# A change to a kernel

A Trainium2 kernel in raw Bass. Each change is traced through the code before it is run; then its result is given, and at the end why.

## The inputs

The reference program's inputs, by name, type and shape:

~~~text
x: float32 [50000, 64]
src: int32 [25000]
dst: int32 [25000]
edge_attr_4: float32 [25000, 4]
edge_type_32: int32 [25000]
node_vec: float32 [50000]
L0_gnn_weight: float32 [32, 64, 64]
L0_gnn_E_per_rel: int32 [32]
L1_gnn_W: float32 [64, 64]
L1_gnn_gamma: float32 [64]
L1_gnn_beta: float32 [64]
L2_gnn_We_k: float32 [64, 1, 64]
L2_gnn_We_b: float32 [1, 64]
L2_gnn_Ws_k: float32 [64, 64]
L2_gnn_Ws_b: float32 [64]
L2_gnn_Wr_k: float32 [64, 1, 64]
L2_gnn_Wr_b: float32 [1, 64]
L2_gnn_Wa_k: float32 [64, 1]
L2_gnn_Wa_b: float32 [1]
L3_gnn_W: float32 [64, 64]
L3_gnn_We: float32 [3, 64]
L3_gnn_be: float32 [64]
L3_gnn_Wpre: float32 [192, 64]
L3_gnn_bpre: float32 [64]
L3_gnn_Wpost: float32 [832, 64]
L3_gnn_bpost: float32 [64]
L3_gnn_Wih: float32 [64, 192]
L3_gnn_bih: float32 [192]
L3_gnn_Whh: float32 [64, 192]
L3_gnn_bhh: float32 [192]
~~~

## The kernel

This version passes the check below. Parts that the changes do not touch are left out, as marked.

~~~python
from contextlib import ExitStack
import concourse.bass as bass
from concourse import mybir
F32 = mybir.dt.float32
BF16 = mybir.dt.bfloat16
I32 = mybir.dt.int32
ALU = mybir.AluOpType
ACT = mybir.ActivationFunctionType
AX = mybir.AxisListType
P = 128
D = 64
EPS = 1e-5
LIMIT = 1e38
FAR = float(1 << 20)
def gnn_kernel(nc, x, src, dst, attr, etype, node_vec, w0, w1, gamma, beta,
               we_k, we_b, ws_k, ws_b, wr_k, wr_b, wa_k, wa_b,
               w3, w3e, b3e, wpre, bpre, wpost, bpost, wih, bih, whh, bhh, out, debug=None):
    N = x.shape[0]
    E = src.shape[0]
    PAIR = 8 * P
    HALF = PAIR // 2
    NPAIR = -(-E // PAIR)
    EP = NPAIR * PAIR
    RQ = EP // 256
# ... lines 25 to 27 left out
    HIN = 2 * -(-N // 512)
    HP = HIN // 2
    ROUNDS = (NPAIR - 3) // 2
    with ExitStack() as ctx:
        def sb(name, shape, dt=F32):
            return ctx.enter_context(nc.sbuf_tensor(name, shape, dt))
        def dram(name, shape, dt=F32):
            return nc.dram_tensor(name, shape, dt).ap()
        sems = {}
        def sem(name):
            if name not in sems:
                sems[name] = nc.alloc_semaphore(name=name.replace(" ", "_"))
            return sems[name]
        def stage_over():
            nc.clear_and_free_semaphores(list(sems.values()))
            sems.clear()
# ... lines 44 to 56 stand in the diff
        def began(i):
            return not isinstance(i, int) or i >= 0
        src_d = dram("src_d", (EP,), I32)
        dst_d = dram("dst_d", (EP + 2,), I32)
        typ_d = dram("typ_d", (EP,), I32)
        att_d = dram("att_d", (EP, 4))
        same_prev_d = dram("same_prev_d", (EP,), BF16)
        same_next_d = dram("same_next_d", (EP,), BF16)
        thi_d = dram("thi_d", (EP,), BF16)
        tlo_d = dram("tlo_d", (EP,), BF16)
        lim_d = dram("lim_d", (EP,), BF16)
        rcnt_d = dram("rcnt_d", (EP,))
        amp_d = dram("amp_d", (EP,))
# ... lines 70 to 76 stand in the diff
            return t.rearrange("(p c) -> p c", p=p)
        def edge_rows(t, i):
            return t[N:N + EP, :].rearrange("(a p c) d -> p a (c d)", p=P, c=8)[:, bass.ds(i, 1), :] \
                .rearrange("p a c -> p (a c)")
        def node_rows(t, i):
            return t[0:N, :].rearrange("(a p c) d -> p a (c d)", a=NPAIR, p=80)[:, bass.ds(i, 1), :] \
                .rearrange("p a c -> p (a c)")
        ident = sb("ident", [P, P])
        ones = sb("ones", [P, P])
        XD = sb("XD", [P, NPAIR * 512])
# ... lines 87 to 92 stand in the diff
        AB = sb("AB", [P, D])
# ... lines 94 to 100 stand in the diff
        W0S = sb("W0S", [P, 4, 4, D])
        bd = {n: sb("bd_" + n, [P, P]) for n in (
            "sumA", "sumB", "ends", "mmA", "mmB", "xxA", "xxB", "mq", "xq", "u0",
            "z", "r", "in", "hz", "hr", "hn")}
        BEFORE = sb("BEFORE", [P, 8 * P])
        for n, name in enumerate(("w1", "wews", "wr", "we", "wa", "dz", "dr", "din")):
            bd[name] = BEFORE[:, n * P:(n + 1) * P]
        attw = sb("attw", [4, P])
# ... lines 109 to 115 stand in the diff
        SQ = [sb(f"SQ{k}", [P, 8, D]) for k in range(2)]
        H = [sb(f"H{k}", [P, 8, 2, D]) for k in range(2)]
        SM = [sb(f"SM{k}", [P, 4, 8]) for k in range(2)]
        big = [sb(f"big{k}", [P, 1024]) for k in range(8)]
        TY = [sb(f"TY{k}", [P, 2, 1024], BF16) for k in range(2)]
        def bc8(t):
            return t.rearrange("p (c o) -> p c o", o=1).broadcast_to([t.shape[0], 8, D])
        def bcd(t, p=P):
            return t.rearrange("p (o d) -> p o d", o=1).broadcast_to([p, 8, D])
# ... lines 125 to 127 left out
        zeros_i = HH[0:1, 0:4 * (EP - E)].bitcast(I32)
        node_n = HH[0:1, 2400:2400 + EP - E + 1].bitcast(I32)
        minus1 = HH[0:1, 3008:3010].bitcast(I32)
        with nc.Block() as block:
            @block.gpsimd
            def _(pool):
# ... lines 134 to 139 left out
                nc.gpsimd.affine_select(out=ident[:], in_=ident[:], compare_op=ALU.not_equal, fill=1.0,
                                        base=0, pattern=[[-1, P]], channel_multiplier=1)
# ... lines 142 to 183 left out
        CHUNK = 1600
# ... lines 185 to 191 left out
        key, counts, rank = big[4][:, 0:1], big[4][:, 1:2 + EP // CHUNK], big[4][:, 32:33]
# ... lines 193 to 200 left out
        with nc.Block() as block:
# ... lines 202 to 240 left out
            def _(dve):
                with dve.If(dve.value_load(unsorted[0:1, 0:1]) != 0):
# ... lines 243 to 247 left out
                    for h in range(2):
                        with dve.Fori(0, COLS // 2) as c:
# ... lines 250 to 253 left out
                            nc.vector.tensor_reduce(key, mine, AX.X, ALU.add).then_inc(sem("key"), 1)
                            dve.wait_ge(sem("key"), n + 1)
# ... lines 256 to 259 left out
                            for m in range(NC):
                                f = halves[m // (NC // 2)][:, (m % (NC // 2)) * CHUNK:(m % (NC // 2) + 1) * CHUNK]
                                nc.vector.tensor_scalar(compared, f, key, None, ALU.is_lt, ALU.add,
                                                        accum_out=counts[:, 1 + m:2 + m]).then_inc(sem("compared"), 1)
# ... lines 264 to 272 left out
            def _(pool):
                with pool.If(pool.value_load(unsorted[0:1, 0:1]) != 0):
                    nc.gpsimd.memset(earlier, 1.0).then_inc(sem("order mask"), 1)
                    pool.wait_ge(sem("order mask"), 1)
                    nc.gpsimd.affine_select(out=earlier, in_=earlier, compare_op=ALU.is_gt, fill=0.0,
                                            base=0, pattern=[[-1, P]], channel_multiplier=1).then_inc(sem("order mask"), 1)
                    pool.sem_inc(sem("rank free"), 1)
                    pool.wait_ge(sem("records landed"), 32)
                    for h in range(2):
                        with pool.Fori(0, COLS // 2) as c:
# ... lines 283 to 286 left out
                            pool.sem_inc(sem("record turn"), 1)
                            nc.gpsimd.indirect_dma_start(sorted_d, bass.IndirectOffsetOnAxis(ap=rank_i, axis=0), record, None).then_inc(sem("record moved"), 16)
                            pool.wait_ge(sem("record moved"), 16 * n + 16)
                            pool.sem_inc(sem("rank free"), 1)
                    pool.sem_inc(sem("records moved"), 1)
        stage_over()
        NB = NPAIR * 8
        def words(t):
            return t[:].rearrange("p c d -> p (c d)")
        DSTS = words(XG[0])[:, 0:NB].bitcast(I32)
        taken = [0]
        def rl(name, dt=F32, w=256):
            words = w * (2 if dt == BF16 else 4) // 4
            t = XD[0:RQ, taken[0]:taken[0] + words]
            taken[0] += words
            return t if dt == F32 else t.bitcast(dt)
        r_src, r_typ, r_dst, r_prev, r_next = (rl(n, I32) for n in ("r_src", "r_typ", "r_dst", "r_prev", "r_next"))
        r_att = rl("r_att", F32, 1024)
        r_e = rl("r_e", I32)
# ... lines 306 to 312 stand in the diff
        carry_col = sb("carry_col", [RQ, 1])
        nv = big[6][0:125, 0:400]
        nvl = big[7][0:125, 0:400]
        nvs = sb("nvs", [125, 1])
        with nc.Block() as block:
            @block.sync
            def _(sp):
                s = sem("rows loaded")
                for t, d in ((r_src, src_d), (r_typ, typ_d), (r_dst, dst_d[1:EP + 1]), (r_prev, dst_d[0:EP]),
                             (r_next, dst_d[2:EP + 2])):
                    sp.dma_start(t[:], flat(d, RQ)).then_inc(s, 16)
# ... lines 324 to 330 stand in the diff
                sp.dma_start(flat(tlo_d, RQ), r_lo[:]).then_inc(w, 16)
                sp.dma_start(flat(lim_d, RQ), r_lim[:]).then_inc(w, 16)
                sp.wait_ge(sem("components"), 5)
                sp.dma_start(flat(ew_d, RQ), r_ew).then_inc(w, 16)
                for n, t in enumerate((r_c0, r_c1, r_c2, r_one)):
                    sp.dma_start(flat(comp_d[n, :], RQ), t).then_inc(w, 16)
                sp.wait_ge(sem("scalers"), 4)
# ... lines 338 to 344 stand in the diff
            @block.vector
            def _(dve):
                dve.wait_ge(sem("rows loaded"), 96)
                f = sem("flags")
                nc.vector.tensor_tensor(r_sp[:], r_dst[:], r_prev[:], ALU.is_equal).then_inc(f, 1)
# ... lines 350 to 358 stand in the diff
                nc.vector.tensor_scalar(f_last, r_sn[:], -1.0, 1.0, ALU.mult, ALU.add).then_inc(f, 1)
                nc.vector.scalar_tensor_tensor(out=f_sc, in0=r_sn[:], scalar=FAR, in1=r_dst[:],
# ... lines 361 to 407 left out
                def placed(t, half):
                    return t.rearrange("p a (j k h) -> p a j k h", j=2, k=2)[:, :, :, half, :]
                for half in range(2):
# ... lines 411 to 414 left out
                    nc.vector.tensor_copy(placed(RCL[:].rearrange("p (a c) -> p a c", c=8), half), turned(3, half)).then_inc(sem("lists"), 1)
                    nc.vector.tensor_copy(placed(LASTF[:].rearrange("p (a c) -> p a c", c=8), half), turned(4, half)).then_inc(sem("lists"), 1)
# ... lines 417 to 421 left out
            def _(act):
                load_log_exp(act)
                act.wait_ge(sem("node_vec loaded"), 16)
                nc.scalar.activation(nvl, nv, ACT.Ln, bias=1.0, accum_out=nvs[:]).then_inc(sem("logs"), 1)
# ... lines 426 to 428 left out
            def _(pe):
                pe.wait_ge(sem("logs"), 1)
                nc.tensor.matmul(PS[2][:, 0:1], ones[0:125, :], nvs[:], start=True, stop=True).then_inc(sem("log sum"), 1)
                pe.wait_ge(sem("count steps"), 4)
# ... lines 433 to 439 stand in the diff
                    for half in range(2):
                        o = (n % 2) * 256 + half * 100
                        nc.tensor.transpose(PS[3 + n // 2][:, o:o + RQ], t[:, half * P:(half + 1) * P],
                                            ident[0:RQ, 0:RQ]).then_inc(sem("lists turned"), 1)
# ... lines 444 to 489 left out
        loads += [(t_we[:], we_k.rearrange("f h d -> f (h d)")), (t_w3[:], w3), (t_wih[:], wih), (t_whh[:], whh),
# ... lines 491 to 493 left out
                  (col(C_WAB), wa_b.rearrange("(o d) -> o d", o=1).broadcast_to([P, 1]))]
# ... lines 495 to 498 left out
        hi_i, lo_i = words(XG[0])[:, 256:256 + NB].bitcast(I32), words(XG[1])[:, 0:NB].bitcast(I32)
        hi_f, lo_f = words(XG[1])[:, 256:256 + NB], words(XC[0])[:, 0:NB]
        numbers_i = words(XC[0])[:, 256:512].bitcast(I32)
        numbers = words(XC[1])[:, 0:128].bitcast(BF16)
        HOT_LO = [TY[k][:].rearrange("p a (b l) -> p (a b) l", l=256) for k in range(2)]
# ... lines 504 to 542 stand in the diff
                for t, v in loads[1::2]:
                    act.dma_start(t, v).then_inc(sem("weights loaded"), 16)
            @block.tensor
            def _(pe):
                for i in range(NPAIR):
                    pe.wait_ge(sem("hot"), 16 * i + 16)
                    for c in range(8):
                        for a in range(2):
# ... lines 551 to 572 stand in the diff
                nc.tensor.transpose(PS[0][0:D, 64:128], t_w3[:], i64)
                nc.tensor.transpose(PS[0][0:D, 192:196], t_e3[:], ident[0:4, 0:4]).then_inc(sem("products"), 1)
# ... lines 575 to 586 left out
                nc.tensor.matmul(PS[5][:, 0:1], ident[:], t_bias[:, 0:1], start=True, stop=True).then_inc(sem("products"), 1)
# ... lines 588 to 593 left out
            def _(dve):
# ... lines 595 to 603 left out
                for h in range(2):
                    for k in range(4):
                        nc.vector.memset(col(C_G0 + k, h * D, (h + 1) * D), float(2 * k + h)).then_inc(sem("constants"), 1)
                    for m in range(2):
                        nc.vector.memset(col(C_L0 + m, h * D, (h + 1) * D), float(2 * m + h)).then_inc(sem("constants"), 1)
                dve.wait_ge(sem("constants"), 19)
                g = sem("groups")
                nc.vector.tensor_scalar(hi_i, DSTS, 8, None, ALU.logical_shift_right).then_inc(g, 1)
                nc.vector.tensor_scalar(lo_i, DSTS, 255, None, ALU.bitwise_and).then_inc(g, 1)
# ... lines 613 to 618 left out
                for i in range(NPAIR):
                    if i >= 2:
                        dve.wait_ge(sem("counted"), i - 1)
                    for c in range(8):
                        n = 8 * i + c
                        nc.vector.tensor_scalar(HOT_LO[i % 2][:, c, :], numbers, lo_f[:, n:n + 1], None, ALU.is_equal).then_inc(sem("hot"), 1)
                        nc.vector.tensor_scalar(hot_hi(i % 2, c), numbers[:, 0:HIN], hi_f[:, n:n + 1], None, ALU.is_equal).then_inc(sem("hot"), 1)
# ... lines 626 to 662 stand in the diff
                nc.vector.tensor_copy(t_sc[:, 0:1], col(C_EMPTY, 0, D)).then_inc(b, 1)
                dve.wait_ge(b, 2)
# ... lines 665 to 674 left out
                for h in range(2):
                    q = slice(h * D, (h + 1) * D)
# ... lines 677 to 724 left out
        S = sb("S", [P, 512])
        CR = sb("CR", [P, 2])
        MASKED = [[big[2 * h + k // 2][:, (k % 2) * 512:(k % 2 + 1) * 512] for k in range(4)] for h in range(2)]
        CHOSEN = [[big[4 + h][:, m * 512:(m + 1) * 512] for m in range(2)] for h in range(2)]
# ... lines 729 to 733 left out
        def ln_sum(dve, t, k, name, i, bias=False):
            v = t
            if bias:
                nc.vector.tensor_tensor(Y[k][:], t, bcd(CB[:]), ALU.add).then_inc(sem(name + " y"), 1)
                dve.wait_ge(sem(name + " y"), i + 1)
                v = Y[k][:]
            nc.vector.tensor_reduce(SM[k][:, 0, :], v, AX.X, ALU.add).then_inc(sem(name + " sum"), 1)
            dve.wait_ge(sem(name + " sum"), i + 1)
            nc.vector.scalar_tensor_tensor(out=XC[k][:], in0=bc8(SM[k][:, 0, :]), scalar=-1.0 / D, in1=v,
                                           op0=ALU.mult, op1=ALU.add).then_inc(sem(name + " centred"), 1)
        def ln_square(act, k, name, i):
            act.wait_ge(sem(name + " centred"), i + 1)
            nc.scalar.activation(SQ[k][:], XC[k][:], ACT.Square).then_inc(sem(name + " squares"), 1)
# ... lines 747 to 749 left out
        def ln_rstd(act, k, name, i):
            act.wait_ge(sem(name + " var"), i + 1)
            nc.scalar.activation(SM[k][:, 2, :], SM[k][:, 1, :], ACT.Ln, scale=1.0 / D, bias=col(C_EPS)).then_inc(sem(name + " log"), 1)
            act.wait_ge(sem(name + " log"), i + 1)
            nc.scalar.activation(SM[k][:, 3, :], SM[k][:, 2, :], ACT.Exp, scale=-0.5).then_inc(sem(name + " rstd"), 1)
# ... lines 755 to 770 left out
        with nc.Block() as block:
            @block.scalar
            def _(act):
                load_log_exp(act)
                def sources(i, k):
                    nc.scalar.activation(ST[k][:, 0, :], LI[:, bass.ds(i, 1), 0, :].rearrange("p a c -> p (a c)"), ACT.Copy).then_inc(sem("l0 sources"), 1)
# ... lines 777 to 848 left out
            def _(pe):
                def turn(i, k):
                    pe.wait_ge(sem("l0 h"), 2 * i + 2)
                    for h in range(2):
                        for j in range(4):
                            ins = nc.tensor.transpose(PS[h][:, j * P:(j + 1) * P],
                                                      H[k][:, 2 * j + h, :, :].rearrange("p b d -> p (b d)"), ident[:])
                        ins.then_inc(sem("l0 turned"), 1)
                def products(i, h):
                    pe.wait_ge(sem("l0 masked"), 8 * i + 4 * h + 4)
                    for m in range(2):
                        for g in range(4):
                            ins = nc.tensor.matmul(PS[2 + 2 * h + m][:], W0S[:, g, 2 * m:2 * m + 2, :].rearrange("p l o -> p (l o)"),
                                                   MASKED[h][g], start=(g == 0), stop=(g == 3))
                    ins.then_inc(sem("l0 products"), 1)
                def back(i):
                    pe.wait_ge(sem("l0 scanned"), 4 * i + 4)
                    for j in range(4):
                        ins = nc.tensor.transpose(PS[7][:, j * P:(j + 1) * P], S[:, j * P:(j + 1) * P], ident[:])
# ... lines 868 to 870 left out
                def body(i, r, k):
# ... lines 872 to 878 left out
                    for h in range(2):
                        pe.wait_ge(sem("l0 chosen"), 4 * i + 2 * h + 2)
                        for m in range(2):
                            ins = nc.tensor.matmul(PS[6][:], bd[("sumA", "sumB")[h]][:], CHOSEN[h][m],
# ... lines 883 to 887 left out
            def _(dve):
# ... lines 889 to 922 left out
                def body(i, r, k):
                    nk, nr = 1 - k, r + k
# ... lines 925 to 948 left out
        def gather_stage(act, i, k, name):
            nc.scalar.activation(ST[k][:, 0, :], IX[:, bass.ds(i * 8, 8)], ACT.Copy).then_inc(sem(name + " staged"), 1)
        def gather(pool, i, k, name, table):
            pool.wait_ge(sem(name + " staged"), i + 1)
            pool.sem_inc(sem(name + " turn"), 1)
            for c in range(8):
                nc.gpsimd.indirect_dma_start(G[k][:, c, :], None, table, bass.IndirectOffsetOnAxis(ap=ST[k][:, 0, c:c + 1], axis=0)).then_inc(sem(f"{name} landed {k}"), 16)
        def turn_rows(pe, k, i, name, out):
# ... lines 957 to 1009 stand in the diff
                    act.wait_ge(sem("l1 elu"), i + 1)
                    nc.scalar.activation(H2[k], HH[:, bass.ds(i * 512, 512)], ACT.Square).then_inc(sem("l1 squared"), 1)
                rounds(act, body)
            @block.tensor
# ... lines 1014 to 1029 stand in the diff
                    pe.wait_ge(sem("l1 squared"), i + 1)
                    total(PS[5], H2[k], False, last).then_inc(sem("l1 summed"), 1)
# ... lines 1032 to 1053 stand in the diff
                    nc.vector.tensor_tensor(U[k], rows(PS[1][:]), bc8(RCL[:, bass.ds(i * 8, 8)]), ALU.mult).then_inc(sem("l1 u"), 1)
                    if more:
                        ln_out(dve, nk, "l1", i + 1)
# ... lines 1057 to 1060 left out
                    nc.vector.scalar_tensor_tensor(out=HH[:, bass.ds(i * 512, 512)], in0=EX[k], scalar=1.0, in1=RU[k],
                                                   op0=ALU.min, op1=ALU.add).then_inc(sem("l1 elu"), 1)
                rounds(dve, body)
        gb = big[0][:, 0:128]
        bn = big[1][:, 0:64 * 8]
        with nc.Block() as block:
            @block.sync
            def _(sp):
                sp.dma_start(gb[:, 0:D], gamma.rearrange("(o d) -> o d", o=1).broadcast_to([P, D])).then_inc(sem("bn loaded"), 16)
                sp.dma_start(gb[:, D:2 * D], beta.rearrange("(o d) -> o d", o=1).broadcast_to([P, D])).then_inc(sem("bn loaded"), 16)
# ... lines 1071 to 1115 left out
        def spread(name, make_z=False):
            stage_over()
            with nc.Block() as block:
# ... lines 1119 to 1175 left out
                def _(dve):
# ... lines 1177 to 1195 left out
                    def body(i, r, k):
                        nk = 1 - k
# ... lines 1198 to 1232 left out
        SS = big[7][:].rearrange("p (n c) -> p n c", n=2)
        MSG = XG
        with nc.Block() as block:
# ... lines 1236 to 1300 left out
            def _(pe):
# ... lines 1302 to 1314 left out
                def body(i, r, k):
# ... lines 1316 to 1320 left out
                    for j in range(4):
                        ins = nc.tensor.matmul(PS[5][:, 2 * j:2 * j + 2], SS[:, 1, j * P:(j + 1) * P], sel[:], start=True, stop=True)
# ... lines 1323 to 1402 left out
        FF = TY[0][:, 1, :].bitcast(F32)
        DP = 125
# ... lines 1405 to 1419 left out
        with nc.Block() as block:
# ... lines 1421 to 1517 left out
            def _(pe):
                def start(i, k):
                    pe.wait_ge(sem("d h"), i + 1)
                    for j in range(4):
                        ins = nc.tensor.transpose(PS[1][:, j * DP:(j + 1) * DP], hrow(k, j)[0:DP, :], ident[0:DP, 0:DP])
# ... lines 1523 to 1535 left out
                def body(i, n, j):
# ... lines 1537 to 1540 left out
                    for j in range(4):
                        for t in (ND, FD0):
                            ins = nc.tensor.matmul(PS[0][0:DP, j * P:(j + 1) * P], t[:, j * DP:(j + 1) * DP], ident[:],
# ... lines 1544 to 1594 left out
        ZZ = BEFORE
# ... lines 1596 to 1605 left out
        with nc.Block() as block:
# ... lines 1607 to 1722 left out
            def _(pe):
# ... lines 1724 to 1734 left out
                def turn(i, k):
# ... lines 1736 to 1749 left out
                def body(i, r, k):
# ... lines 1751 to 1756 left out
                    for h, c in enumerate(both):
                        nc.tensor.matmul(PS[3][:], bd[("mmA", "mmB")[h]][:], MM[:, c], start=False, stop=False)
                        ins = nc.tensor.matmul(PS[3][:], bd[("xxA", "xxB")[h]][:], S2[:, c], start=False, stop=False)
# ... lines 1760 to 1886 left out
~~~

## The check

Each version is built for the chip and then run in the instruction-level simulator with its race detector on. The run must end, and the outputs must be finite and agree with the reference within bounds. A version can fail by a data race, a semaphore race, a deadlock, NaN or inf, wrong values, a read of memory that it has not written, or a refusal by the build. The simulator fills memory that was never written with NaN and refuses most reads of bytes that still belong to an earlier tile. The race detector takes semaphore waits and drains, with what follows from them, as order. Queue order serves between TensorE's matmuls and transposes, except in the row-tile case below; on another engine it does not order a compute instruction's write after an earlier compute instruction's read, whatever the distance. It also counts as data races, when nothing orders them, two engines on one PSUM bank and 32-partition quadrant, reads included; two matmuls from different row tiles of one tiling mode into one bank and quadrant; and two Pool instructions in which different Q7 cores both read or both write the same 16 partitions, the cores being counted from each operand's start partition. A wait on an engine's compute instruction covers its earlier compute instructions. Most reads of SBUF or PSUM bytes last written under another tensor's name are refused, padding included.

## Change 1, to the kernel above

~~~diff
--- before.py
+++ after.py
@@ -44,13 +44,13 @@
             nc.all_engine_barrier()
         def load_log_exp(act):
             nc.scalar.preload_act_table_set("natural_log_exp_and_others")
-        def rounds(eng, body, first=0, peel=0):
+        def rounds(eng, body, first=0, peel=0, tail=0):
             for i in range(peel):
                 body(i, i // 2, i % 2)
-            with eng.Fori(first // 2, ROUNDS) as r:
+            with eng.Fori(first // 2, ROUNDS - tail // 2) as r:
                 body(2 * r, r, 0)
                 body(2 * r + 1, r, 1)
-            for i in range(2 * ROUNDS, NPAIR):
+            for i in range(2 * ROUNDS - tail, NPAIR):
                 body(i, i // 2, i % 2)
         def exists(i):
             return not isinstance(i, int) or i < NPAIR
@@ -70,7 +70,7 @@
         att_amp_d = dram("att_amp_d", (EP,))
         ew_d = dram("ew_d", (EP,))
         comp_d = dram("comp_d", (4, EP))
-        where_d = dram("where_d", (HIN * 256, 1), I32)
+        slo_d = dram("slo_d", (EP,), BF16)
         ta = dram("ta", (N + EP, D))
         tb = dram("tb", (N + EP, D))
         def flat(t, p):
@@ -87,6 +87,7 @@
         HH = sb("HH", [P, NPAIR * 512])
         LI = sb("LI", [P, NPAIR, 3, 8], I32)
         IX = sb("IX", [P, NPAIR * 8], I32)
+        WHERE = sb("WHERE", [P, 2, 2 * HIN], BF16)
         LASTF = sb("LASTF", [P, NPAIR * 8])
         RCL = sb("RCL", [P, NPAIR * 8])
         CB = sb("CB", [P, D])
@@ -94,7 +95,7 @@
         cols = sb("cols", [P, 32])
         (C_EPS, C_NLIM, C_ATT, C_WEB, C_WAB, C_SGN, C_PRE, C_SPRE, C_POST, C_Z, C_R, C_IN, C_HN,
          C_DZ, C_DR, C_DIN, C_AVG, C_RAVG, C_ONE, C_G0, C_G1, C_G2, C_G3, C_L0, C_L1,
-         C_EMPTY, C_TWO, C_C) = range(28)
+         C_EMPTY, C_TWO, C_C, C_LANE) = range(29)
         def col(n, a=0, b=P):
             return cols[a:b, n:n + 1]
         PS = [ctx.enter_context(nc.psum_tensor(f"ps{n}", [P, 512], F32)) for n in range(8)]
@@ -109,7 +110,6 @@
         sel = sb("sel", [P, 2])
         G = [sb(f"G{k}", [P, 8, D]) for k in range(2)]
         XG = [sb(f"XG{k}", [P, 8, D]) for k in range(2)]
-        MG = [sb(f"MG{k}", [P, 8], I32) for k in range(2)]
         ST = [sb(f"ST{k}", [P, 2, 8], I32) for k in range(2)]
         Y = [sb(f"Y{k}", [P, 8, D]) for k in range(2)]
         XC = [sb(f"XC{k}", [P, 8, D]) for k in range(2)]
@@ -306,7 +306,8 @@
         r_sp, r_sn, r_hi, r_lo, r_lim = (rl(n, BF16) for n in ("r_sp", "r_sn", "r_hi", "r_lo", "r_lim"))
         f_src, f_dst, f_sc, f_cnt, f_last = (big[n][0:RQ, 0:256] for n in range(5))
         r_ef, r_st, r_loc = (big[n][0:RQ, 256:512] for n in range(3))
-        r_hii, r_loi = (rl(n, I32) for n in ("r_hii", "r_loi"))
+        r_hii, r_loi, r_sli = (rl(n, I32) for n in ("r_hii", "r_loi", "r_sli"))
+        r_slo = rl("r_slo", BF16)
         r_rc, r_lg, r_s, r_q, r_rl = (big[n][0:RQ, 512:768] for n in range(5))
         r_ew, r_c0, r_c1, r_c2, r_one = (big[n][0:RQ, 768:1024] for n in range(5))
         carry_row = sb("carry_row", [1, RQ + 1])
@@ -324,7 +325,8 @@
                 sp.dma_start(r_att[:], att_d.rearrange("(p c) d -> p (c d)", p=RQ)).then_inc(s, 16)
                 sp.dma_start(nv, flat(node_vec, 125)).then_inc(sem("node_vec loaded"), 16)
                 w = sem("edge values written")
-                sp.wait_ge(sem("flags"), 10)
+                sp.wait_ge(sem("flags"), 12)
+                sp.dma_start(flat(slo_d, RQ), r_slo[:]).then_inc(w, 16)
                 sp.dma_start(flat(same_prev_d, RQ), r_sp[:]).then_inc(w, 16)
                 sp.dma_start(flat(same_next_d, RQ), r_sn[:]).then_inc(w, 16)
                 sp.dma_start(flat(thi_d, RQ), r_hi[:]).then_inc(w, 16)
@@ -338,7 +340,7 @@
                 sp.dma_start(flat(rcnt_d, RQ), r_rc).then_inc(w, 16)
                 sp.dma_start(flat(amp_d, RQ), r_s).then_inc(w, 16)
                 sp.dma_start(flat(att_amp_d, RQ), r_q).then_inc(w, 16)
-                sp.wait_ge(w, 16 * 13)
+                sp.wait_ge(w, 16 * 14)
             @block.gpsimd
             def _(pool):
                 nc.gpsimd.iota(r_e[:], [[1, 256]], base=0, channel_multiplier=256).then_inc(sem("edge numbers"), 1)
@@ -350,9 +352,11 @@
                 nc.vector.tensor_tensor(r_sn[:], r_dst[:], r_next[:], ALU.is_equal).then_inc(f, 1)
                 nc.vector.tensor_scalar(r_hii[:], r_typ[:], 2, None, ALU.logical_shift_right).then_inc(f, 1)
                 nc.vector.tensor_scalar(r_loi[:], r_typ[:], 3, None, ALU.bitwise_and).then_inc(f, 1)
-                dve.wait_ge(f, 4)
+                nc.vector.tensor_scalar(r_sli[:], r_src[:], 127, None, ALU.bitwise_and).then_inc(f, 1)
+                dve.wait_ge(f, 5)
                 nc.vector.tensor_copy(r_hi[:], r_hii[:]).then_inc(f, 1)
                 nc.vector.tensor_copy(r_lo[:], r_loi[:]).then_inc(f, 1)
+                nc.vector.tensor_copy(r_slo[:], r_sli[:]).then_inc(f, 1)
                 nc.vector.tensor_copy(f_src, r_src[:]).then_inc(f, 1)
                 nc.vector.tensor_copy(f_dst, r_dst[:]).then_inc(f, 1)
                 nc.vector.tensor_scalar(r_lim[:], r_sp[:], 2 * LIMIT, -LIMIT, ALU.mult, ALU.add).then_inc(f, 1)
@@ -433,7 +437,7 @@
                 nc.tensor.transpose(PS[0][0:1, 0:RQ], r_loc[:, 255:256], ident[0:RQ, 0:RQ]).then_inc(sem("carry turned"), 1)
                 pe.wait_ge(sem("count steps"), 7)
                 nc.tensor.transpose(PS[1][0:RQ, 0:1], carry_row[:, 0:RQ], ident[0:1, 0:1]).then_inc(sem("carry turned"), 1)
-                pe.wait_ge(sem("flags"), 10)
+                pe.wait_ge(sem("flags"), 12)
                 pe.wait_ge(sem("far"), 1)
                 pe.wait_ge(sem("counts"), 1)
                 for n, t in enumerate((f_src, f_dst, f_sc, f_cnt, f_last)):
@@ -504,39 +508,30 @@
         def hot_hi(k, c):
             return words((SQ, Y)[c // 4][k]).bitcast(BF16)[:, (c % 4) * HIN:(c % 4 + 1) * HIN]
         hist = words(G[0])[:, 0:2 * HIN].rearrange("p (a h) -> p a h", h=HIN)
-        upto, before = words(G[1])[:, 0:P], words(G[1])[0:HP, P:P + HP]
-        totals, prefix = words(G[1])[0:HP, 300:302], words(G[1])[0:HP, 302:304]
-        node_i, last_i, lane_i, pair_i, quarter_i, half_i, row_f, where_i = (
-            big[n][0:HP, 512:1024] if n == 6 else big[n][0:HP, 512:1024].bitcast(I32) for n in range(8))
+        upto = words(G[1])[:, 0:P]
+        group_one, group_sum = words(G[1])[:, P:P + HIN], big[7][:, 512:512 + HIN + 1]
+        last_i, lane_i, pair_i, quarter_i, half_i, row_f = (
+            big[n][:, 512:512 + 2 * HIN] if n == 5 else big[n][:, 512:512 + 2 * HIN].bitcast(I32) for n in range(6))
         BLOCKS = ("w1", "wr", "we", "z", "r", "in", "hz", "hr", "hn")
         with nc.Block() as block:
             @block.gpsimd
             def _(pool):
                 nc.gpsimd.iota(numbers_i, [[1, 256]], base=0, channel_multiplier=0).then_inc(sem("numbers"), 1)
-                nc.gpsimd.iota(node_i, [[HP * 256, 2], [1, 256]], base=0, channel_multiplier=256).then_inc(sem("nodes numbered"), 1)
-                nc.gpsimd.memset(upto, 1.0).then_inc(sem("orders set"), 1)
-                nc.gpsimd.memset(before, 1.0).then_inc(sem("orders set"), 1)
+                nc.gpsimd.memset(upto, 1.0).then_inc(sem("order set"), 1)
                 for t in BLOCKS:
                     nc.gpsimd.memset(bd[t][:], 0.0).then_inc(sem("blocks cleared"), 1)
                 for t in ("sumA", "sumB", "wews", "wa", "mmA", "mmB", "xxA", "xxB", "u0",
                           "dz", "dr", "din"):
                     nc.gpsimd.memset(bd[t][:], 0.0).then_inc(sem("products cleared"), 1)
                 nc.gpsimd.memset(sel[:], 0.0).then_inc(sem("products cleared"), 1)
-                pool.wait_ge(sem("orders set"), 2)
+                pool.wait_ge(sem("order set"), 1)
                 nc.gpsimd.affine_select(out=upto, in_=upto, compare_op=ALU.is_ge, fill=0.0,
-                                        base=0, pattern=[[1, P]], channel_multiplier=-1).then_inc(sem("orders"), 1)
-                nc.gpsimd.affine_select(out=before, in_=before, compare_op=ALU.is_gt, fill=0.0,
-                                        base=0, pattern=[[1, HP]], channel_multiplier=-1).then_inc(sem("orders"), 1)
+                                        base=0, pattern=[[1, P]], channel_multiplier=-1).then_inc(sem("order"), 1)
             @block.sync
             def _(sp):
                 sp.wait_ge(sem("blocks cleared"), len(BLOCKS))
                 for t, v in loads[::2]:
                     sp.dma_start(t, v).then_inc(sem("weights loaded"), 16)
-                sp.wait_ge(sem("where"), 1)
-                for a in range(2):
-                    sp.dma_start(flat(where_d[a * HP * 256:(a + 1) * HP * 256, :].rearrange("n o -> (n o)"), HP),
-                                 where_i[:, a * 256:(a + 1) * 256]).then_inc(sem("where written"), 16)
-                sp.wait_ge(sem("where written"), 32)
             @block.scalar
             def _(act):
                 act.wait_ge(sem("blocks cleared"), len(BLOCKS))
@@ -551,22 +546,13 @@
                             ins = nc.tensor.matmul(PS[6 + a][:, 0:HIN], HOT_LO[i % 2][:, c, a * P:(a + 1) * P], hot_hi(i % 2, c),
                                                    start=(i + c == 0), stop=(i == NPAIR - 1 and c == 7))
                     ins.then_inc(sem("counted"), 1)
-                pe.wait_ge(sem("orders"), 2)
+                pe.wait_ge(sem("order"), 1)
                 pe.wait_ge(sem("histogram"), 2)
-                for hf in range(2):
-                    low, high = (hist[:, a, hf * HP:(hf + 1) * HP] for a in range(2))
-                    o = hf * 256
-                    nc.tensor.matmul(PS[4][0:HP, hf:hf + 1], low, ones[:, 0:1], start=True, stop=False)
-                    nc.tensor.matmul(PS[4][0:HP, hf:hf + 1], high, ones[:, 0:1], start=False, stop=True).then_inc(sem("totals"), 1)
-                    nc.tensor.matmul(PS[2][0:HP, o:o + P], low, upto, start=True, stop=True)
-                    nc.tensor.matmul(PS[2][0:HP, o + P:o + 2 * P], high, upto, start=True, stop=False)
-                    nc.tensor.matmul(PS[2][0:HP, o + P:o + 2 * P], low, ones[:], start=False, stop=True)
-                    nc.tensor.transpose(PS[3][0:HP, o:o + P], low, ident[:])
-                    nc.tensor.transpose(PS[3][0:HP, o + P:o + 2 * P], high, ident[:]).then_inc(sem("cumulated"), 1)
-                pe.wait_ge(sem("totals kept"), 1)
-                nc.tensor.matmul(PS[5][0:HP, 0:1], before, totals[:, 0:1], start=True, stop=True)
-                nc.tensor.matmul(PS[5][0:HP, 1:2], before, totals[:, 1:2], start=True, stop=False)
-                nc.tensor.matmul(PS[5][0:HP, 1:2], ones[0:HP, 0:HP], totals[:, 0:1], start=False, stop=True).then_inc(sem("prefixes"), 1)
+                for a in range(2):
+                    nc.tensor.matmul(PS[3][:, 0:HIN], ones[:], hist[:, a, :], start=(a == 0), stop=(a == 1))
+                nc.tensor.matmul(PS[2][:, 0:HIN], upto, hist[:, 0, :], start=True, stop=True)
+                nc.tensor.matmul(PS[2][:, HIN:2 * HIN], upto, hist[:, 1, :], start=True, stop=False)
+                nc.tensor.matmul(PS[2][:, HIN:2 * HIN], ones[:], hist[:, 0, :], start=False, stop=True).then_inc(sem("cumulated"), 1)
                 pe.wait_ge(sem("weights loaded"), 16 * len(loads))
                 i64 = ident[0:D, 0:D]
                 nc.tensor.transpose(PS[0][0:D, 0:64], t_we[:], i64)
@@ -626,37 +612,42 @@
                 dve.wait_ge(sem("counted"), NPAIR)
                 for a in range(2):
                     nc.vector.tensor_copy(hist[:, a, :], PS[6 + a][:, 0:HIN]).then_inc(sem("histogram"), 1)
-                dve.wait_ge(sem("totals"), 2)
-                nc.vector.tensor_copy(totals, PS[4][0:HP, 0:2]).then_inc(sem("totals kept"), 1)
                 w = sem("where steps")
-                dve.wait_ge(sem("prefixes"), 1)
-                nc.vector.tensor_scalar(prefix, PS[5][0:HP, 0:2], -1.0, None, ALU.add).then_inc(w, 1)
-                dve.wait_ge(sem("cumulated"), 2)
-                dve.wait_ge(w, 1)
-                for hf in range(2):
-                    o = slice(hf * 256, (hf + 1) * 256)
-                    nc.vector.tensor_scalar(last_i[:, o], PS[2][0:HP, o], prefix[:, hf:hf + 1], None, ALU.add).then_inc(w, 1)
+                nc.vector.memset(group_one, 1.0).then_inc(w, 1)
+                nc.vector.memset(group_sum[:, 0:1], 0.0).then_inc(w, 1)
+                dve.wait_ge(sem("cumulated"), 1)
+                dve.wait_ge(w, 2)
+                nc.vector.tensor_tensor_scan(group_sum[:, 1:HIN + 1], group_one, PS[3][:, 0:HIN], 0.0, ALU.mult, ALU.add).then_inc(w, 1)
                 dve.wait_ge(w, 3)
+                for a in range(2):
+                    o = slice(a * HIN, (a + 1) * HIN)
+                    nc.vector.scalar_tensor_tensor(out=last_i[:, o], in0=PS[2][:, o], scalar=-1.0, in1=group_sum[:, 0:HIN],
+                                                   op0=ALU.add, op1=ALU.add).then_inc(w, 1)
+                dve.wait_ge(w, 5)
                 nc.vector.tensor_scalar(lane_i, last_i, 127, None, ALU.bitwise_and).then_inc(w, 1)
                 nc.vector.tensor_scalar(quarter_i, last_i, 7, None, ALU.logical_shift_right).then_inc(w, 1)
                 nc.vector.tensor_scalar(half_i, last_i, 9, None, ALU.logical_shift_right).then_inc(w, 1)
                 nc.vector.tensor_scalar(pair_i, last_i, 10, None, ALU.logical_shift_right).then_inc(w, 1)
-                dve.wait_ge(w, 7)
+                dve.wait_ge(w, 9)
                 nc.vector.tensor_scalar(quarter_i, quarter_i, 3, None, ALU.bitwise_and).then_inc(w, 1)
                 nc.vector.tensor_scalar(half_i, half_i, 1, None, ALU.bitwise_and).then_inc(w, 1)
-                dve.wait_ge(w, 9)
+                dve.wait_ge(w, 11)
                 nc.vector.scalar_tensor_tensor(out=row_f, in0=lane_i, scalar=8.0, in1=half_i, op0=ALU.mult, op1=ALU.add).then_inc(w, 1)
-                dve.wait_ge(w, 10)
+                dve.wait_ge(w, 12)
                 nc.vector.scalar_tensor_tensor(out=row_f, in0=quarter_i, scalar=2.0, in1=row_f, op0=ALU.mult, op1=ALU.add).then_inc(w, 1)
-                dve.wait_ge(w, 11)
+                dve.wait_ge(w, 13)
                 nc.vector.scalar_tensor_tensor(out=row_f, in0=pair_i, scalar=float(PAIR), in1=row_f, op0=ALU.mult, op1=ALU.add).then_inc(w, 1)
-                dve.wait_ge(w, 12)
-                dve.wait_ge(sem("nodes numbered"), 1)
-                nc.vector.scalar_tensor_tensor(out=row_f, in0=row_f, scalar=float(N), in1=node_i, op0=ALU.add, op1=ALU.subtract).then_inc(w, 1)
-                dve.wait_ge(w, 13)
-                nc.vector.scalar_tensor_tensor(out=row_f, in0=PS[3][0:HP, :], scalar=0.0, in1=row_f, op0=ALU.is_gt, op1=ALU.mult).then_inc(w, 1)
                 dve.wait_ge(w, 14)
-                nc.vector.tensor_tensor(where_i, row_f, node_i, ALU.add).then_inc(sem("where"), 1)
+                nc.vector.tensor_scalar(row_f, row_f, 1.0, None, ALU.add).then_inc(w, 1)
+                dve.wait_ge(w, 15)
+                nc.vector.scalar_tensor_tensor(out=last_i, in0=hist[:].rearrange("p a h -> p (a h)"), scalar=0.0, in1=row_f,
+                                               op0=ALU.is_gt, op1=ALU.mult).then_inc(w, 1)
+                dve.wait_ge(w, 16)
+                nc.vector.tensor_scalar(quarter_i, last_i, 8, None, ALU.logical_shift_right).then_inc(w, 1)
+                nc.vector.tensor_scalar(half_i, last_i, 255, None, ALU.bitwise_and).then_inc(w, 1)
+                dve.wait_ge(w, 18)
+                nc.vector.tensor_scalar(WHERE[:, 0, :], quarter_i, 256.0, None, ALU.mult).then_inc(w, 1)
+                nc.vector.tensor_copy(WHERE[:, 1, :], half_i).then_inc(w, 1)
                 dve.wait_ge(sem("products"), 1)
                 nc.vector.tensor_copy(t_big[4][0:D, 0:128], PS[0][0:D, 0:128]).then_inc(b, 1)
                 nc.vector.tensor_copy(t_e3t, PS[0][0:D, 192:196]).then_inc(f, 1)
@@ -957,53 +948,58 @@
             for j in range(4):
                 ins = nc.tensor.transpose(out[:, j * P:(j + 1) * P], hrow(k, j), ident[:])
             ins.then_inc(sem(name + " turned"), 1)
+        KEYS, key_i = big[4][:, 0:NB], [big[4][:, 256 * n:256 * n + NB].bitcast(I32) for n in (1, 2)]
+        groups_i, GROUPS = big[5][:, 512:512 + 2 * HIN].bitcast(I32), big[5][:, 0:2 * HIN]
+        picked = [big[6][:, n * HIN:(n + 1) * HIN].bitcast(BF16) for n in range(4)]
+        found, moved = [big[7][:, 16 * k:16 * k + 8] for k in range(2)], big[7][:, 64:72]
+        key_now = [big[7][:, 32 + 16 * k:40 + 16 * k] for k in range(2)]
+        LOOK = (2, 3, 6, 7)
         with nc.Block() as block:
             @block.gpsimd
             def _(pool):
-                def find(i, k):
-                    pool.wait_ge(sem("l1 sources"), i + 1)
-                    pool.sem_inc(sem("l1 find turn"), 1)
-                    for c in range(8):
-                        nc.gpsimd.indirect_dma_start(MG[k][:, c:c + 1], None, where_d, bass.IndirectOffsetOnAxis(ap=ST[k][:, 1, c:c + 1], axis=0)).then_inc(sem(f"l1 found {k}"), 16)
-                find(0, 0)
-                find(1, 1)
+                nc.gpsimd.iota(groups_i, [[1, 2 * HIN]], base=0, channel_multiplier=0).then_inc(sem("l1 groups"), 1)
+                nc.gpsimd.iota(moved.bitcast(I32), [[0, 8]], base=0, channel_multiplier=1).then_inc(sem("l1 lanes"), 1)
                 def body(i, r, k):
                     gather(pool, i, k, "l1", ta)
-                    if exists(i + 2):
-                        find(i + 2, k)
                 rounds(pool, body)
             @block.sync
             def _(sp):
+                def load_lanes(i, k):
+                    sp.dma_start(TY[k][:, 0, :], slo_d[bass.ds(i * PAIR, PAIR)].rearrange("(o c) -> o c", o=1)
+                                 .broadcast_to([P, PAIR])).then_inc(sem(f"l1 lanes landed {k}"), 16)
+                load_lanes(0, 0)
+                load_lanes(1, 1)
                 load_flags(sp, FL[0], same_prev_d, 0, "l1 flags landed 0")
                 load_flags(sp, FL[1], same_prev_d, 1, "l1 flags landed 1")
+                for i in range(2, 4):
+                    sp.wait_ge(sem("l1 hot"), i - 1)
+                    load_lanes(i, i % 2)
                 def body(i, r, k):
+                    if exists(i + 4):
+                        sp.wait_ge(sem("l1 hot"), i + 3)
+                        sp.sem_inc(sem("l1 sp turn"), 1)
+                        load_lanes(i + 4, k)
                     if exists(i + 2):
                         sp.wait_ge(sem("l1 scanned"), 4 * i + 4)
                         load_flags(sp, FL[k], same_prev_d, i + 2, f"l1 flags landed {k}")
-                rounds(sp, body)
+                rounds(sp, body, tail=2)
             @block.scalar
             def _(act):
                 load_log_exp(act)
-                def sources(i, k):
-                    nc.scalar.activation(ST[k][:, 1, :], LI[:, bass.ds(i, 1), 0, :].rearrange("p a c -> p (a c)"), ACT.Copy).then_inc(sem("l1 sources"), 1)
-                def found(i, n, k):
-                    act.wait_ge(sem(f"l1 found {k}"), 128 * n + 128)
-                    nc.scalar.activation(IX[:, bass.ds(i * 8, 8)], MG[k][:], ACT.Copy).then_inc(sem("l1 found kept"), 1)
-                    nc.scalar.activation(ST[k][:, 0, :], MG[k][:], ACT.Copy).then_inc(sem("l1 staged"), 1)
-                sources(0, 0)
-                sources(1, 1)
-                found(0, 0, 0)
-                sources(2, 0)
-                found(1, 0, 1)
-                ln_square(act, 0, "l1", 0)
-                ln_rstd(act, 0, "l1", 0)
+                def keep(i, k):
+                    act.wait_ge(sem("l1 staged"), i + 1)
+                    nc.scalar.activation(IX[:, bass.ds(i * 8, 8)], ST[k][:, 0, :], ACT.Copy).then_inc(sem("l1 kept"), 1)
+                for i in range(3):
+                    if i == 2:
+                        ln_square(act, 0, "l1", 0)
+                        ln_rstd(act, 0, "l1", 0)
+                    keep(i, i % 2)
                 def body(i, r, k):
+                    if exists(i + 1):
+                        ln_square(act, 1 - k, "l1", i + 1)
                     if exists(i + 3):
-                        sources(i + 3, 1 - k)
-                    if exists(i + 2):
-                        found(i + 2, r + 1, k)
-                    if exists(i + 1):
-                        ln_square(act, 1 - k, "l1", i + 1)
+                        keep(i + 3, 1 - k)
+                    if exists(i + 1):
                         ln_rstd(act, 1 - k, "l1", i + 1)
                     act.wait_ge(sem("l1 u"), i + 1)
                     nc.scalar.activation(rows(EX[k]), U[k], ACT.Exp).then_inc(sem("l1 exp"), 1)
@@ -1014,16 +1010,32 @@
             def _(pe):
                 def total(ps, rhs, first, last):
                     return nc.tensor.matmul(ps[:], ones[:], rhs, start=first, stop=last, skip_group_check=True)
+                def look(i, k, columns):
+                    pe.wait_ge(sem("l1 hot"), i + 1)
+                    for c in columns:
+                        if not (isinstance(i, int) and i == 0 and c < 4):
+                            pe.wait_ge(sem("l1 picked"), 8 * i + c - 3)
+                        at = (c % 2) * 512 + (c // 2) * P
+                        for n in range(2):
+                            ins = nc.tensor.matmul(PS[LOOK[c % 4]][:, 0:2 * HIN], TY[k][:, 1, at:at + P], WHERE[:, n, :],
+                                                   start=(n == 0), stop=(n == 1))
+                        ins.then_inc(sem("l1 looked"), 1)
                 pe.wait_ge(sem("l1 zeros"), 1)
                 total(PS[4], H2[0], True, False)
                 total(PS[5], H2[0], True, False).then_inc(sem("l1 sums open"), 1)
+                for i in range(3):
+                    look(i, i % 2, range(8))
                 def body(i, r, k):
                     pe.wait_ge(sem("l1 h"), i + 1)
                     turn_rows(pe, k, i, "l1", PS[0])
+                    if exists(i + 3):
+                        look(i + 3, 1 - k, range(0, 4))
                     pe.wait_ge(sem("l1 scanned"), 4 * i + 4)
                     for j in range(4):
                         ins = nc.tensor.matmul(PS[1][:, j * P:(j + 1) * P], S[:, j * P:(j + 1) * P], bd["w1"][:], start=True, stop=True)
                     ins.then_inc(sem("l1 products"), 1)
+                    if exists(i + 3):
+                        look(i + 3, 1 - k, range(4, 8))
                     last = isinstance(i, int) and i == NPAIR - 1
                     pe.wait_ge(sem("l1 elu"), i + 1)
                     total(PS[4], HH[:, bass.ds(i * 512, 512)], False, last)
@@ -1032,22 +1044,71 @@
                 rounds(pe, body)
             @block.vector
             def _(dve):
+                def hot(i, n, k):
+                    dve.wait_ge(sem(f"l1 lanes landed {k}"), 16 * n + 16)
+                    if not (isinstance(i, int) and i < 2):
+                        dve.wait_ge(sem("l1 looked"), 8 * i - 8)
+                    nc.vector.tensor_scalar(TY[k][:, 1, :], TY[k][:, 0, :], col(C_LANE), None, ALU.is_equal).then_inc(sem("l1 hot"), 1)
+                def pick(i, k, key):
+                    for c in range(8):
+                        dve.wait_ge(sem("l1 looked"), 8 * i + c + 1)
+                        if not (isinstance(i, int) and i == 0 and c < 4):
+                            dve.wait_ge(sem("l1 picked"), 8 * i + c - 3)
+                        nc.vector.scalar_tensor_tensor(out=picked[c % 4], in0=GROUPS, scalar=key[:, c:c + 1], in1=PS[LOOK[c % 4]][:, 0:2 * HIN],
+                                                       op0=ALU.is_equal, op1=ALU.mult, accum_out=found[k][:, c:c + 1]).then_inc(sem("l1 picked"), 1)
+                def place(i, k):
+                    p = sem("l1 placed")
+                    own = LI[:, bass.ds(i, 1), 0, :].rearrange("p a c -> p (a c)")
+                    dve.wait_ge(sem("l1 picked"), 8 * i + 8)
+                    nc.vector.scalar_tensor_tensor(out=moved, in0=found[k], scalar=float(N - 1), in1=own, op0=ALU.add, op1=ALU.subtract).then_inc(p, 1)
+                    dve.wait_ge(p, 2 * i + 1)
+                    nc.vector.scalar_tensor_tensor(out=moved, in0=found[k], scalar=0.0, in1=moved, op0=ALU.is_gt, op1=ALU.mult).then_inc(p, 1)
+                    dve.wait_ge(p, 2 * i + 2)
+                    if not (isinstance(i, int) and i < 2):
+                        dve.wait_ge(sem("l1 kept"), i - 1)
+                    nc.vector.tensor_tensor(ST[k][:, 0, :], moved, own, ALU.add).then_inc(sem("l1 staged"), 1)
                 nc.vector.memset(CR[:], 0.0).then_inc(sem("l1 carry clear"), 1)
                 nc.vector.memset(H2[0], 0.0).then_inc(sem("l1 zeros"), 1)
-                dve.wait_ge(sem("l1 landed 0"), 128)
-                ln_sum(dve, G[0][:], 0, "l1", 0)
+                g = sem("l1 keys")
+                dve.wait_ge(sem("l1 groups"), 1)
+                nc.vector.tensor_copy(GROUPS, groups_i).then_inc(g, 1)
+                dve.wait_ge(sem("l1 lanes"), 1)
+                nc.vector.tensor_copy(col(C_LANE), moved.bitcast(I32)[:, 0:1]).then_inc(g, 1)
+                sources = LI[:, :, 0, :]
+                as_list = lambda t: t.rearrange("p (a c) -> p a c", c=8)
+                nc.vector.tensor_scalar(as_list(key_i[0]), sources, 7, None, ALU.logical_shift_right).then_inc(g, 1)
+                nc.vector.tensor_scalar(as_list(key_i[1]), sources, 8, None, ALU.logical_shift_right).then_inc(g, 1)
+                dve.wait_ge(g, 4)
+                nc.vector.tensor_scalar(key_i[0], key_i[0], 1, None, ALU.bitwise_and).then_inc(g, 1)
+                dve.wait_ge(g, 5)
+                nc.vector.scalar_tensor_tensor(out=KEYS, in0=key_i[0], scalar=float(HIN), in1=key_i[1], op0=ALU.mult, op1=ALU.add).then_inc(g, 1)
+                dve.wait_ge(g, 6)
+                for i in range(3):
+                    hot(i, i // 2, i % 2)
+                    if i == 2:
+                        dve.wait_ge(sem("l1 landed 0"), 128)
+                        ln_sum(dve, G[0][:], 0, "l1", 0)
+                    pick(i, i % 2, KEYS[:, 8 * i:8 * i + 8])
+                    place(i, i % 2)
                 ln_var(dve, 0, "l1", 0)
                 ln_out(dve, 0, "l1", 0)
                 dve.wait_ge(sem("l1 sums open"), 1)
                 def body(i, r, k):
                     nk, nr = 1 - k, r + k
                     more = exists(i + 1)
+                    if exists(i + 3):
+                        hot(i + 3, r + 1 + k, nk)
+                        nc.vector.tensor_copy(key_now[nk], KEYS[:, bass.ds(i * 8 + 24, 8)]).then_inc(sem("l1 key"), 1)
                     if more:
                         dve.wait_ge(sem(f"l1 landed {nk}"), 128 * nr + 128)
                         ln_sum(dve, G[nk][:], nk, "l1", i + 1)
                     dve.wait_ge(sem("l1 turned"), i + 1)
                     dve.wait_ge(sem(f"l1 flags landed {k}"), 32 * r + 32)
                     scan_pair(dve, S, FL[k], PS[0], CR, "l1 scanned", 4 * i)
+                    if exists(i + 3):
+                        dve.wait_ge(sem("l1 key"), i + 1)
+                        pick(i + 3, nk, key_now[nk])
+                        place(i + 3, nk)
                     if more:
                         ln_var(dve, nk, "l1", i + 1)
                     dve.wait_ge(sem("l1 products"), i + 1)
~~~

### Trace

1. Hunks in order.
- `rounds` gains `tail`.
- DRAM `where_d` goes and `slo_d` comes. SBUF `WHERE` comes, `MG` goes, and column `C_LANE` = 28 is added to `cols`, which has 32.
- Rows stage: `r_sli` and `r_slo` in XD; "flags" 10→12; "edge values written" 13→14 DMAs.
- Weights stage: `upto` stays; `group_one` (G[1]) and `group_sum` (big[7]) are new; index lists cover 128 partitions of big[0..5]; PS[2] and PS[3] change; the "where steps" chain is rewritten.
- l1: views into big[4..7]; SP loads lanes into TY[k][:,0]; DVE does `hot`, `pick`, `place`; PE does `look` in banks 2, 3, 6, 7; ACT does `keep`.

2. Sizes. `r_*` rows of 256 with `half * 100` offsets suit RQ = 100, so EP = 25600, NPAIR = 25, NB = 200. `node_rows` gives N = 25·80·8 = 16000, so HIN = 64 and ROUNDS = 11.

3. Flags. `dve.wait_ge(f, 5)` follows five increments. Then come hi, lo, slo, src, dst, lim and f_last: 5+6+1 = 12. Both `wait_ge(sem("flags"), 12)` lines match. The DMA total is 13+1 = 14. XD has 12800 words, so 384 more fit.

4. Prefix arithmetic. `upto` keeps k ≤ m, so PS[2] first half is the cumulative low lane count. The second half adds `ones` times low. The second `start=True` clears bank 2's bits, but the first group is already finished; the following `start=False` lands on columns whose bits the preceding matmul set, so it adds. PS[3] holds group totals in every partition. The scan writes columns 1..64 and column 0 is zeroed, so `group_sum[:, 0:HIN]` is exclusive. last = within − 1 + before: right. Each DVE instruction here takes one PSUM input, as the Trainium skill's PSUM page requires.

5. The `w` chain: 2 memsets, scan 3, two lists 5, one mask and three shifts 9, two masks 11, row 12, 13, 14, plus one 15, masked 16, splits 18. Every wait equals the count before it. `last_i` is overwritten at 16 after its readers at 9; `quarter_i` after its reader at 13. A count of zero can give last = −1, whose logical shift is large but finite, and `is_gt` multiplies it by 0.

6. Does BF16 lose digits? Row+1 ≤ 25600 splits into high ≤ 100 times 256 and low ≤ 255; both fit eight significant bits. The matmul pair adds them in fp32 PSUM. Lanes 0..127 are exact too.

7. Do the new lists collide with weight tiles? The old ones used 512 columns in 32 partitions; the new ones use 128 columns in 128. The placements of `t_*` are left out, so partitions 32 to 127 cannot be closed from the print. No printed line shows a collision.

8. Lookup index. hist is [lane, a, h]. Key is ((s>>7)&1)·64 + (s>>8), the same order as WHERE's flat columns. Row is lane·8 + 2·quarter + half, so list column c holds chunk half = c%2, quarter = c//2; `at = (c % 2) * 512 + (c // 2) * P` agrees. `place` gives N−1+row+1 = N+row when found, else own.

9. SP lanes. load(2) waits hot ≥ 1 and load(3) hot ≥ 2. Body i loads i+4 at hot ≥ i+3, meaning hot(i+2) has read that slot, which in turn waited for its landing. Only one DMA per semaphore is therefore in flight. `tail=2`: Fori runs r = 0..9, i ≤ 19, then 20..24 are static; i = 20 loads 24 and i = 21 loads none. hot(i+3, r+1+k): i = 0 gives pair 3, n = 1; i = 1 gives pair 4, n = 2. Right. Other engines' loops reach i = 21, with pair 24 last; 22..24 skip.

10. TY hot half. hot(i) waits looked 8i−8, which is looks 0..i−2 finished. i = 3: 16, both prologue pairs. i = 12: 88, pairs 0..10. The slot is free.

11. Banks. look(i,c) waits picked 8i+c−3, the pick of the same bank four columns earlier; pick(c) waits looked 8i+c+1. So DVE and TensorE never share one of 2, 3, 6, 7 unordered. Banks 0, 1, 4, 5 carry the older work.

12. Could it deadlock in body i? PE's first half of look(i+3) needs picked up to 8i+24, all from pair i+2, done in DVE's previous body. DVE scans after `turned`, then picks c = 0..3. PE passes `scanned`, does products, then the second half needing 8i+25..8i+28, which those picks give. ACT squares i+1 before `keep`, so `ln_var` after `place` gets its squares; place(i+3) needs kept ≥ i+2, from ACT body i−2 or the prologue. Prologue: `centred` comes before pick(2), place(2) needs kept ≥ 1, and `ln_rstd` waits for a var that DVE reaches next. SP loads i+3 in body i−1 before its `scanned` wait. No cycle.

13. ST and G reuse. place(2) follows `landed 0` ≥ 128; place(i+3) follows `landed nk` ≥ 128·nr+128, gather i+1 on the same slot, so the offsets have been read. gather(i+3) waits staged, a DVE increment issued after `ln_sum(i+1)` read G[nk]. `keep` readers are covered by `kept`.

14. DVE's own reuse. `picked[c % 4]` is guarded by picked −3. `found[k]` is read in place(i−2), before the picks waited for. `moved` is rewritten after picked 8i+8, a later instruction than the earlier `staged`. Inside `place`, p counts 2i+1 and 2i+2 match. `key_now[nk]` is rewritten after pick(i+1), covered by place(i+1)'s wait. Its copy is awaited through "l1 key" ≥ i+1. C_LANE's reading of `moved` is closed by `wait_ge(g, 4)`.

15. First writers: GROUPS, KEYS and C_LANE are covered by g = 6; WHERE is written whole in an earlier block. Views in big[7]: 0–8, 16–24, 32–40, 48–56, 64–72, disjoint. Where U, EX, RU, H2 and FL live is left out; an overlap with big[4..7] cannot be excluded, nor is one shown.

16. `accum_out` on `scalar_tensor_tensor`: the output is BF16 but the accumulator column is fp32. VectorE computes in fp32, so the one nonzero product reaches the sum unrounded, if the sum precedes output conversion. The reduction being a sum is the builder's meaning; the printed lines do not contradict it. SBUF grows by 448 bytes.

17. Weighing. No printed line gives a fault. The riskiest new access is `pick` reading PSUM while TensorE refills the banks; it is closed by `pe.wait_ge(sem("l1 picked"), 8 * i + c - 3)`. What remains is the hidden placements (steps 7, 15) and the accumulator form. The forecast is that the version should pass; wrong values would come next.

Verdict before the run: it passes the check (chance of passing: 77 in 100).

### Result

The version passed the check. It also gave the right result on a Trainium2 chip.

## Why change 1 passed

A near version failed with a data race:

~~~text
RaceCondition: Single-core race (core 0)
WRITE(big6) without proper synchronization with prior op WRITE(big6) which is DVE instruction #1114, but this WRITE is only synchronized with DVE instructions through #1113.
[cut]
~~~

From that version to this one:

~~~diff
--- before.py
+++ after.py
@@ -951,5 +951,5 @@
         KEYS, key_i = big[4][:, 0:NB], [big[4][:, 256 * n:256 * n + NB].bitcast(I32) for n in (1, 2)]
         groups_i, GROUPS = big[5][:, 512:512 + 2 * HIN].bitcast(I32), big[5][:, 0:2 * HIN]
-        picked = big[6][:, 0:HIN].bitcast(BF16)
+        picked = [big[6][:, n * HIN:(n + 1) * HIN].bitcast(BF16) for n in range(4)]
         found, moved = [big[7][:, 16 * k:16 * k + 8] for k in range(2)], big[7][:, 64:72]
         key_now = [big[7][:, 32 + 16 * k:40 + 16 * k] for k in range(2)]
@@ -1053,5 +1053,7 @@
                     for c in range(8):
                         dve.wait_ge(sem("l1 looked"), 8 * i + c + 1)
-                        nc.vector.scalar_tensor_tensor(out=picked, in0=GROUPS, scalar=key[:, c:c + 1], in1=PS[LOOK[c % 4]][:, 0:2 * HIN],
+                        if not (isinstance(i, int) and i == 0 and c < 4):
+                            dve.wait_ge(sem("l1 picked"), 8 * i + c - 3)
+                        nc.vector.scalar_tensor_tensor(out=picked[c % 4], in0=GROUPS, scalar=key[:, c:c + 1], in1=PS[LOOK[c % 4]][:, 0:2 * HIN],
                                                        op0=ALU.is_equal, op1=ALU.mult, accum_out=found[k][:, c:c + 1]).then_inc(sem("l1 picked"), 1)
                 def place(i, k):
~~~

The place most easily broken is the scratch output of `pick`. Each pick is a DVE instruction that writes a BF16 product nobody reads; only `accum_out` matters. In the near version all picks wrote one `picked`, and the only wait between the picks of one pair was `dve.wait_ge(sem("l1 looked"), 8 * i + c + 1)`. With four banks in `LOOK`, TensorE may finish that look before the preceding pick ends, so the wait says nothing about that pick. Two DVE writes to `big6` then stand unordered: the message names DVE #1114 as the earlier write and says the later one is synchronized only through #1113. That these are two neighbouring picks is likely; the message prints no tile name beyond `big6`.

This version gives four `picked` slices of HIN words and waits `dve.wait_ge(sem("l1 picked"), 8 * i + c - 3)`. Before pick c of pair i that count means the pick four columns earlier, the last user of `picked[c % 4]`, has finished. For i = 0, c = 4 it is 1. The first four picks need no wait: their slices are fresh. The same count lets `look` refill the bank.

The deciding rule is the check's: semaphore waits and drains make order, and DVE queue order does not. The message applies it to two writes.

The trace in hindsight. The forecast was right. Step 14 names what decided it, the four slices of `picked[c % 4]`, which the near version lacked ("`picked[c % 4]` is guarded by picked −3"); step 11 gives the matching bank guard. Step 2's N = 16000 is unsupported: `node_rows` prints no `c`, and `nv` loads `node_vec` as 125 by 400, which, at one value per node, gives N = 50000 and HIN = 196. The figures built on HIN = 64 in steps 4, 7, 8 and 16 fall with it, but no semaphore count depends on them. In step 10, the 16 covers pairs 0 and 1, while the prologue has three pairs. Step 16 rested on a guess that the accumulator sums and is not rounded to BF16; the pass and the chip's right result settle that for this kernel. Steps 7 and 15 rested on left-out placements; the pass shows no collision the check catches, and the right chip result agrees.

To carry over. When a repeated VectorE instruction writes a throwaway output, check that a wait or an explicit drain covers the last user of that slice; a wait on the producer of its input need not order the two writes.
